# A change to a kernel

A Trainium2 kernel in raw Bass. Each change is traced through the code before it is run; then its result is given, and at the end why.

## The inputs

From the reference program:

~~~python
kernel_name = 'mk_seq_postln_d1_jaxref_r8_9094c1'
~~~

The reference program's inputs, by name, type and shape:

~~~text
L0_attn_x: float32 [2, 512, 512]
L0_attn_in_proj_w: float32 [18560, 512]
L0_attn_conv_w: float32 [10240, 1, 4]
L0_attn_conv_b: float32 [10240]
L0_attn_dt_bias: float32 [128]
L0_attn_A_log: float32 [128]
L0_attn_D: float32 [128]
L0_attn_norm_w: float32 [8192]
L0_attn_out_proj_w: float32 [512, 8192]
L0_ffn_lora_A: float32 [8, 16, 512]
L0_ffn_lora_B: float32 [8, 512, 16]
L0_ffn_W: float32 [512, 512]
L0_ffn_bias: float32 [512]
L0_ffn_lora_weights: float32 [8]
~~~

## The kernel

This version passes the check below. Parts that the changes do not touch are left out, as marked.

~~~python
import concourse.bass as bass
from concourse import mybir
from contextlib import ExitStack
F32 = mybir.dt.float32
F32R = mybir.dt.float32r
ALU = mybir.AluOpType
ACT = mybir.ActivationFunctionType
AX = mybir.AxisListType
P = 128
BATCH, SEQ, HID = 2, 512, 512
TOK = BATCH * SEQ
KC = HID // P
HEADS, HD, NST, GROUPS, TAPS = 128, 64, 128, 8, 4
INTER = HEADS * HD
CHUNKS = TOK // P
CPB = CHUNKS // BATCH
UNITS = 2 * GROUPS
UH = HEADS // UNITS
UT = UH * HD // P
GW = INTER // GROUPS
EPS = 1e-5
TILE_GATE, TILE_HS, TILE_B, TILE_C, TILE_DT = 0, INTER // P, 2 * INTER // P, 2 * INTER // P + GROUPS, 2 * INTER // P + 2 * GROUPS
WORK = [
# ... lines 24 to 29 left out
FIRST = [("DT", 0, (0, 1)), ("B", 0, (0, 1)), ("G0", 0, (0,)), ("C", 0, (0, 1)), ("G0", 1, (0,)), ("H", 0, (0, 1)),
         ("G0", 2, (0,)), ("H", 1, (0, 1)), ("G0", 3, (0,)), ("H", 2, (0, 1)), ("H", 3, (0, 1))]
class Tile:
    def __init__(self, kind, j, batches, n, item, e):
        self.kind, self.j, self.batches, self.n, self.item, self.e = kind, j, batches, n, item, e
def _tiles(work, e):
    out, n, item = [], 0, 0
    for step_e, chunk, (kind, j, batches) in work:
        out.append((step_e, chunk, Tile(kind, j, batches, n, item, step_e)))
        n, item = n + 1, item + len(batches)
    return out, n, item
_pro, PRE_TILES, PRE_ITEMS = _tiles([(1, 7, w) for w in FIRST], 1)
PROLOGUE = [t for _, _, t in _pro]
_all, GRP_TILES, GRP_ITEMS = _tiles([(e, c, w) for e in range(2) for c in range(8) for w in WORK[e][c]], 0)
STEP_TILES = [[[t for te, tc, t in _all if (te, tc) == (e, c)] for c in range(8)] for e in range(2)]
LOOP_TILES = [t for _, _, t in _all]
BANKS = 3
assert PRE_ITEMS % BANKS == 0 and GRP_ITEMS % BANKS == 0 and GRP_TILES % 2 == 0
WO_LOADS = {STEP_TILES[0][4][0].n: (0, 1, (0, 1, 2, 3)), STEP_TILES[1][4][0].n: (1, 0, (0, 1)), 2: (0, 0, (2, 3))}
def wait(eng, sem, value):
    if not (isinstance(value, int) and value <= 0):
        eng.wait_ge(sem, value)
def bcast(ap, at, n):
    dims = [list(d) for d in ap.ap]
    return bass.AP(tensor=ap.tensor, offset=ap.offset, ap=dims[:at] + [[0, n]] + dims[at:])
def mixer_ffn_kernel(nc, x_t, x_tok, w_t, unit_chan, group_chan, dt_bias, a_log, wo_t,
                     ffn_w, lora_a, lora_b, lora_w, ffn_bias, eye, upper, out):
    ctx = ExitStack()
    with ctx:
        def sb(name, shape, dt=F32):
            return ctx.enter_context(nc.sbuf_tensor(name, shape, dt))
        def sem(name):
            return ctx.enter_context(nc.semaphore(name))
        def pair(name):
            return [sem(f"{name}{i}") for i in range(2)]
        acum_d = nc.dram_tensor("acum_d", (HEADS, TOK), F32, kind="Internal").ap()
        eacum_d = nc.dram_tensor("eacum_d", (HEADS, TOK), F32, kind="Internal").ap()
        elast_d = nc.dram_tensor("elast_d", (HEADS, CHUNKS), F32, kind="Internal").ap()
        tok_d = nc.dram_tensor("tok_d", (P, UNITS, 3 * CHUNKS * UH), F32, kind="Internal").ap()
# ... lines 69 to 75 left out
        cb = sb("cb", [P, CHUNKS, P])
# ... lines 77 to 80 left out
        decay = sb("decay", [P, 2, UH, P])
# ... lines 82 to 93 left out
        tok = sb("tok", [P, 2, 3, CHUNKS, UH])
# ... lines 95 to 110 left out
        proj = [ctx.enter_context(nc.psum_tensor(f"proj{i}", [P, SEQ], F32)) for i in range(BANKS)]
        p_hid = ctx.enter_context(nc.psum_tensor("p_hid", [P, UH, HD], F32))
        p_yd = ctx.enter_context(nc.psum_tensor("p_yd", [P, UT, P], F32))
        p_st = ctx.enter_context(nc.psum_tensor("p_st", [P, 512], F32))
        p_out = ctx.enter_context(nc.psum_tensor("p_out", [P, HID], F32))
        p_misc = ctx.enter_context(nc.psum_tensor("p_misc", [P, 512], F32))
        x_loaded = [sem(f"x_loaded{k}") for k in range(KC)]
        cst_loaded, acc_loaded = sem("cst_loaded"), sem("acc_loaded")
        raw_loaded, wo_loaded, decay_loaded, eac_loaded = pair("raw_loaded"), [sem(f"wo_loaded{i}") for i in range(UT)], pair("decay_loaded"), pair("eac_loaded")
        unit_loaded, group_loaded = pair("unit_loaded"), sem("group_loaded")
        x_hi_ready, x_lo_ready = sem("x_hi_ready"), sem("x_lo_ready")
        w_hi_ready, w_lo_ready = sem("w_hi_ready"), sem("w_lo_ready")
        wo_hi_ready, wo_lo_ready = sem("wo_hi_ready"), sem("wo_lo_ready")
        proj_ready = sem("proj_ready")
        proj_free = [sem(f"proj_free{i}") for i in range(BANKS)]
        tap3_done, tap2_done, tap1_done = sem("tap3_done"), sem("tap2_done"), sem("tap1_done")
        hs_ready, b_ready, c_ready = sem("hs_ready"), sem("b_ready"), sem("c_ready")
        hid_ready, xdt_ready, xd_ready = sem("hid_ready"), sem("xdt_ready"), sem("xd_ready")
        cb_ready, cb_taken = sem("cb_ready"), sem("cb_taken")
        seg_ready, clamped, exp_ready, mix_ready = sem("seg_ready"), sem("clamped"), sem("exp_ready"), sem("mix_ready")
        yoff_ready, yoff_scaled = sem("yoff_ready"), sem("yoff_scaled")
        yd_ready, dskip_done, dh_ready, y_ready = sem("yd_ready"), sem("dskip_done"), sem("dh_ready"), sem("y_ready")
        gated, ghi_ready, glo_ready, sq_ready, sqs_ready = sem("gated"), sem("ghi_ready"), sem("glo_ready"), sem("sq_ready"), sem("sqs_ready")
        sqt_ready = sem("sqt_ready")
        st_ready, state_decayed, state_ready = sem("st_ready"), sem("state_decayed"), sem("state_ready")
        out_ready, half_saved, out_summed, out_added = sem("out_ready"), sem("half_saved"), sem("out_summed"), sem("out_added")
        var_ready, var_taken, rs_ready = sem("var_ready"), sem("var_taken"), sem("rs_ready")
        dve_pre, act_pre, pe_pre, pool_pre = sem("dve_pre"), sem("act_pre"), sem("pe_pre"), sem("pool_pre")
        acum_stored, toks_stored = sem("acum_stored"), sem("toks_stored")
        scanned, tok_laid, tok_here = sem("scanned"), sem("tok_laid"), sem("tok_here")
        bn_done, ln_stats, ln_rstd, ln_done = pair("bn_done"), pair("ln_stats"), pair("ln_rstd"), pair("ln_done")
        ln_shifted = sem("ln_shifted")
        ffn_loaded, coef_ready, stored = sem("ffn_loaded"), sem("coef_ready"), sem("stored")
        ln_turned, yt_copied, lora_mid, lora_copied, ffn_out, ffn_sum, biased = (
            sem("ln_turned"), sem("yt_copied"), sem("lora_mid"), sem("lora_copied"), sem("ffn_out"), sem("ffn_sum"),
# ... lines 146 to 148 left out
        tok_all = acc[:].rearrange("p a b -> p (a b)")[:, 0:3 * CHUNKS * HEADS].rearrange(
            "p (u q c h) -> p u q c h", u=UNITS, q=3, c=CHUNKS)
        ffn_ops = hs[:, 0, :, :].rearrange("p a b -> p (a b)")
        ffn_w_sb = ffn_ops[:, 0:KC * HID].rearrange("p (k n) -> p k n", k=KC)
# ... lines 153 to 157 left out
        G = GROUPS - 1
        FFN_BANK = lambda t: proj[1][:] if t < CPB or t % 2 == 0 else p_st[:]
        block = ctx.enter_context(nc.Block())
        def step(g, e, c):
            return g * 16 + (8 * e + c)
        def carried(g, e, c):
            return g * 12 + (6 * e + 3 * (c // CPB) + c % CPB)
        def updates(g, e, c):
            return g * 12 + (6 * e + 3 * (c // CPB) + min(c % CPB + 1, 3))
        def decays(g, e, c):
            return g * 8 + (4 * e + 2 * (c // CPB) + min(c % CPB, 2))
        def after(e, c):
            return (0, e, c + 1) if c < 7 else ((0, 1, 0) if e == 0 else (1, 0, 0))
        def tile_n(g, t):
            return t.n if g is None else g * GRP_TILES + (PRE_TILES + t.n)
        def item_n(g, t, i):
            return t.item + i if g is None else g * GRP_ITEMS + (PRE_ITEMS + t.item + i)
        def bank(t, i):
            return (t.item + i) % BANKS
        def bank_use(g, t, i):
            k = (t.item + i) // BANKS + 1
            return k if g is None else g * (GRP_ITEMS // BANKS) + (PRE_ITEMS // BANKS + k)
        def conv_n(g, t, i):
            if g is None:
                return sum(2 for s in PROLOGUE if s.kind in "BCH" and s.n < t.n) + i + 1
            before = sum(2 for s in LOOP_TILES if s.kind in "BCH" and s.n < t.n)
            return g * (2 * (2 * UT + 2)) + (2 * (UT + 2) + before + i + 1)
        def unit_of(g, t):
            if g is None:
                return 0
            return 2 * g + (t.e if t.kind == "G1" else t.e + 1)
        def uslot_of(t):
            return t.e if t.kind == "G1" else 1 - t.e
        def wslot(g, t):
            return (t.n if g is None else PRE_TILES + t.n) % 2
        def tiles_of(e, c, last):
            return [t for t in STEP_TILES[e][c] if not (last and e == 1 and t.kind != "G1")]
        def split_after(e, c, i, last):
            n = STEP_TILES[e][c][i].n + 2
            off, t = divmod(n, GRP_TILES)
            t = LOOP_TILES[t]
            if last and (off or (t.e == 1 and t.kind != "G1")):
                return None
            return off, t
        def groups(eng, body):
            body(0, False)
            with eng.Fori(1, GROUPS - 1) as g:
                body(g, False)
            body(GROUPS - 1, True)
        def raw_round(g, t):
            return t.n // 2 + 1 if g is None else g * (GRP_TILES // 2) + ((PRE_TILES + t.n) // 2 + 1)
        def wo_src(j):
            return wo_raw[:, j, :] if j < 2 else c_new[:, (j - 2) * HID:(j - 1) * HID]
        def chan_count(g, t):
            if g is None:
                return 16
            return 48 * g + (32 if t.e == 0 else 80)
        def free_w(eng, g, t):
            seq = PROLOGUE if g is None else LOOP_TILES
            k = t.n - 2
            if k >= 0:
                eng.wait_ge(proj_ready, item_n(g, seq[k], len(seq[k].batches) - 1) + 1)
            elif g is not None:
                if isinstance(g, int) and g == 0:
                    p = PROLOGUE[k]
                    eng.wait_ge(proj_ready, item_n(None, p, len(p.batches) - 1) + 1)
                else:
                    p = LOOP_TILES[k]
                    eng.wait_ge(proj_ready, item_n(g - 1, p, len(p.batches) - 1) + 1)
        def load_unit(q, u, slot):
            q.dma_start(tok[:, slot].rearrange("p a b c -> p (a b c)"),
                         tok_d[:, bass.ds(u, 1), :].rearrange("p o n -> p (o n)")).then_inc(unit_loaded[slot], 16)
            load_elast(q, u, slot)
        def load_elast(q, u, slot):
            src = elast_d[bass.ds(u * UH, UH), :].rearrange("a b -> (a b)")
            q.dma_start(elast[:, slot].rearrange("p a b -> p (a b)"),
                         bass.AP(tensor=src.tensor, offset=src.offset, ap=[[0, P], [1, UH * CHUNKS]])).then_inc(unit_loaded[slot], 16)
        def load_channels(q, u, slot):
            q.dma_start(uch[:, slot, :], unit_chan[bass.ds(u, 1)].rearrange("o p n -> p (o n)")).then_inc(unit_loaded[slot], 16)
        def load_group(q, g):
            q.dma_start(gch[:].rearrange("p a b -> p (a b)"),
                         group_chan[bass.ds(g, 1)].rearrange("o p n -> p (o n)")).then_inc(group_loaded, 16)
        def load_decay(q, g, e, c):
            wait(q, yd_ready, step(g, e, c) - 1)
            src = acum_d[bass.ds((2 * g + e) * UH, UH), c * P:(c + 1) * P]
            q.dma_start(decay[:, c % 2], bass.AP(tensor=src.tensor, offset=src.offset,
                                                  ap=[[0, P], [TOK, UH], [1, P]])).then_inc(decay_loaded[c % 2], 16)
        def load_eac(q, g, e, c):
            slot = (carried(0, e, c) - 1) % 2
            wait(q, dh_ready, step(g, e, c) - 1)
            for h2 in range(2):
                src = eacum_d[bass.ds((2 * g + e) * UH + h2, 1), c * P:(c + 1) * P]
                q.dma_start(eac[h2 * HD:(h2 + 1) * HD, slot],
                             bass.AP(tensor=src.tensor, offset=src.offset,
                                     ap=[[0, HD], [2 * TOK, UT], [1, P]])).then_inc(eac_loaded[slot], 16)
        @block.sync
        def _(sp):
            def load_w(g, t):
                n = tile_n(g, t) - 1
                if g is None and t.n < 2:
                    n = 0
                wait(sp, w_hi_ready, n)
                wait(sp, w_lo_ready, n)
                sp.dma_start(raw[:, wslot(g, t), :], w_src(g, t)).then_inc(raw_loaded[wslot(g, t)], 16)
            def load_wo(g, e, j):
                n = (2 * g + (e - 1)) * UT + (j + 1)
                wait(sp, wo_hi_ready, n)
                wait(sp, wo_lo_ready, n)
                sp.dma_start(wo_src(j), wo_t[bass.ds((2 * g + e) * UT + j, 1)].rearrange("o p n -> p (o n)")
                             ).then_inc(wo_loaded[j], 16)
            def w_src(g, t):
                if t.kind == "DT":
                    at = TILE_DT
                elif t.kind in "BC":
                    at = {"B": TILE_B, "C": TILE_C}[t.kind] + (0 if g is None else g + 1)
                else:
                    at = (TILE_HS if t.kind == "H" else TILE_GATE) + unit_of(g, t) * UT + t.j
                return w_t[bass.ds(at, 1)].rearrange("o p n -> p (o n)")
# ... lines 276 to 298 left out
            load_w(0, LOOP_TILES[0])
            sp.wait_ge(tok_laid, 6)
            sp.dma_start(tok_d.rearrange("p u n -> p (u n)"),
                         tok_all.rearrange("p u q c h -> p (u q c h)")).then_inc(toks_stored, 16)
            load_w(0, LOOP_TILES[1])
            sp.wait_ge(acum_stored, 48)
            for slot in range(2):
                sp.wait_ge(unit_loaded[slot], 16)
                load_elast(sp, slot, slot)
            load_eac(sp, 0, 0, 1)
            sp.wait_ge(toks_stored, 16)
            sp.wait_ge(tok_here, 1)
            sp.dma_start(acc[:], x_tok).then_inc(acc_loaded, 16)
            def body(g, last):
                for e in range(2):
                    for c in range(8):
                        for t in STEP_TILES[e][c]:
                            first = isinstance(g, int) and g == 0 and t.n < 2
                            if t in tiles_of(e, c, last) and not first:
                                load_w(g, t)
                            if t.n in WO_LOADS:
                                off, we, js = WO_LOADS[t.n]
                                if not (last and off):
                                    for j in js:
                                        load_wo(g + off, we, j)
            groups(sp, body)
            sp.wait_ge(gated, step(GROUPS - 1, 1, 0))
            for dst, src in ((ffn_w_sb, ffn_w), (lora_a_sb, lora_a), (lora_b_sb, lora_b),
                             (bias_sb, bass.AP(tensor=ffn_bias.tensor, offset=0, ap=[[0, P], [1, HID]])),
# ... lines 328 to 334 left out
        def _(pe):
# ... lines 336 to 351 left out
            def front(g, e, c):
                u = 2 * g + e
                wait(pe, xdt_ready, step(g, e, c))
                if c == 0 or c == CPB:
                    pe.wait_ge(hs_ready, 8 * u + 8)
                for j in range(UT):
                    mm = nc.tensor.transpose(p_hid[:, 2 * j:2 * j + 2, :].rearrange("p a b -> p (a b)"),
                                             hs[:, e, j, c * P:(c + 1) * P], ident[:])
                mm.then_inc(hid_ready, 1)
                if e == 0:
                    if c % CPB == 0:
                        pe.wait_ge(b_ready, 2 * g + 2)
                        pe.wait_ge(c_ready, 2 * g + 2)
                    wait(pe, cb_taken, 8 * g + c)
                    wait(pe, var_taken, 8 * g - 2 + min(c, 2))
                    cols = slice(c * P, (c + 1) * P)
                    nc.tensor.matmul(p_misc[:, 0:P], bT[:, cols], cT[:, cols], start=True, stop=True)
                    nc.tensor.transpose(p_misc[:, P:2 * P], bT[:, cols], ident[:]).then_inc(cb_ready, 1)
# ... lines 370 to 397 left out
            def to_tokens(n, src):
                banks = [p_hid[:].rearrange("p a b -> p (a b)"), p_yd[:].rearrange("p a b -> p (a b)")]
                for h in range(2):
                    wait(pe, tok_laid, n + h - 1)
                    for i in range(4):
                        mm = nc.tensor.transpose(banks[h][:, i * P:(i + 1) * P], src[:, (4 * h + i) * P:(4 * h + i + 1) * P], ident[:])
                    mm.then_inc(pe_pre, 1)
            def turn(t):
                pe.wait_ge(ln_done[0], t + 1)
                wait(pe, yt_copied, t)
                if t == 0:
                    for tile in LOOP_TILES:
                        if tile.kind == "G1" and tile.e == 1:
                            pe.wait_ge(proj_free[bank(tile, 0)], bank_use(G, tile, 0))
                for k in range(KC):
                    mm = nc.tensor.transpose(proj[0][:, k * P:(k + 1) * P], acc[:, t, k * P:(k + 1) * P], ident[:])
                mm.then_inc(ln_turned, 1)
            def lora_down(t):
                pe.wait_ge(ffn_loaded, 80)
                pe.wait_ge(yt_copied, t + 1)
                wait(pe, lora_copied, t)
                for k in range(KC):
                    mm = nc.tensor.matmul(proj[2][:, 0:P], lora_a_sb[:, k, :], yT(t)[:, k, :],
                                          start=(k == 0), stop=(k == KC - 1))
                mm.then_inc(lora_mid, 1)
            def ffn(t):
                if t == CPB + 1:
                    pe.wait_ge(yoff_scaled, carried(G, 1, 7))
                wait(pe, ffn_sum, t if t <= CPB else t - 1)
                for k in range(KC):
                    nc.tensor.matmul(FFN_BANK(t), yT(t)[:, k, :], ffn_w_sb[:, k, :], start=(k == 0), stop=False)
                pe.wait_ge(lora_copied, t + 1)
                pe.wait_ge(coef_ready, 1)
                nc.tensor.matmul(FFN_BANK(t), midT(t), lora_b_sb, start=False, stop=True).then_inc(ffn_out, 1)
# ... lines 432 to 443 left out
            for t in PROLOGUE[9:]:
                project(None, t)
            pe.wait_ge(tok_laid, 6)
            pe.wait_ge(pool_pre, 1)
            def body(g, last):
                for e in range(2):
                    for c in range(8):
# ... lines 451 to 464 left out
                        pe.wait_ge(xdt_ready, s + 1)
                        pe.wait_ge(mix_ready, s + 1)
                        wait(pe, y_ready, s)
                        for h in range(UH):
# ... lines 469 to 510 left out
        def _(act):
            def split_hi(g, t):
                s = wslot(g, t)
                act.wait_ge(raw_loaded[s], 16 * raw_round(g, t))
                free_w(act, g, t)
                nc.scalar.activation(w_hi[:, s].rearrange("p a b -> p (a b)"), raw[:, s, :], ACT.Copy).then_inc(w_hi_ready, 1)
            def drain_proj(g, t):
                for i, b in enumerate(t.batches):
                    act.wait_ge(proj_ready, item_n(g, t, i) + 1)
                    src = proj[bank(t, i)][:]
                    u, us = unit_of(g, t), uslot_of(t)
                    cols = slice(b * SEQ, (b + 1) * SEQ)
                    if t.kind in ("G0", "G1"):
                        wait(act, gated, 8 * u if t.kind == "G1" else 8 * u - 4)
                        nc.scalar.activation(gate[:, b, t.j, :], src, ACT.Silu).then_inc(proj_free[bank(t, i)], 1)
                        continue
                    if t.kind == "H":
                        wait(act, gated, 8 * u - 8)
                        dst, w, bias = hs[:, us, t.j, cols], conv_w(us, t.j, 3), conv_w(us, t.j, 4)
                        act.wait_ge(unit_loaded[us], chan_count(g, t))
                    else:
                        k = "BC".index(t.kind)
                        if t.kind == "C":
                            wait(act, c_ready, 0 if g is None else 2 * g + 2)
                            wait(act, wo_lo_ready, 0 if g is None else (2 * g + 2) * UT)
                        dst, w, bias = (bT, c_new)[k][:, cols], gch[:, k, 3:4], gch[:, k, 4:5]
                        act.wait_ge(group_loaded, 16 if g is None else 16 * g + 32)
                    nc.scalar.activation(dst, src, ACT.Identity, scale=w, bias=bias).then_inc(tap3_done, 1)
            def silus(g, tiles):
                for t in tiles:
                    for i, b in enumerate(t.batches):
                        cols = slice(b * SEQ, (b + 1) * SEQ)
                        act.wait_ge(proj_free[bank(t, i)], bank_use(g, t, i))
                        if t.kind == "H":
                            v = hs[:, uslot_of(t), t.j, cols]
                            nc.scalar.activation(v, v, ACT.Silu).then_inc(hs_ready, 1)
                        elif t.kind == "B":
                            nc.scalar.activation(bT[:, cols], bT[:, cols], ACT.Silu).then_inc(b_ready, 1)
                        else:
                            nc.scalar.activation(cT[:, cols], c_new[:, cols], ACT.Silu).then_inc(c_ready, 1)
            def lookahead(g, e, c, i, last):
                nxt = split_after(e, c, i, last)
                if nxt:
                    split_hi(g + nxt[0], nxt[1])
            def wo_split_hi(g, e, js):
                for j in js:
                    act.wait_ge(wo_loaded[j], 32 * g + 16 * (e + 1))
                    wait(act, out_ready, step(g, e, 0))
                    nc.scalar.activation(wo_hi[:, j, :], wo_src(j), ACT.Identity,
                                         scale=norm_w(e, j)).then_inc(wo_hi_ready, 1)
            shifted = [0]
            def normalize(w, t):
                act.wait_ge(ln_rstd[w], t + 1)
                nc.scalar.activation(acc[:, t, :], acc[:, t, :], ACT.Identity, bias=minus_mean[:, w]).then_inc(ln_shifted, 1)
                shifted[0] += 1
                act.wait_ge(ln_shifted, shifted[0])
                nc.scalar.activation(acc[:, t, :], acc[:, t, :], ACT.Identity, scale=rstd[:, w]).then_inc(ln_done[w], 1)
            def copy_turned(t):
                act.wait_ge(ln_turned, t + 1)
                wait(act, ffn_out, t - 1)
                nc.scalar.activation(yT(t), proj[0][:].rearrange("p (k l) -> p k l", k=KC),
                                     ACT.Copy).then_inc(yt_copied, 1)
            def copy_lora(t):
                act.wait_ge(lora_mid, t + 1)
                nc.scalar.activation(midT(t), proj[2][:, 0:P], ACT.Copy).then_inc(lora_copied, 1)
            def exps(g, e, c):
                act.wait_ge(clamped, step(g, e, c) + 1)
                nc.scalar.activation(decay[:, c % 2], decay[:, c % 2], ACT.Exp).then_inc(exp_ready, 1)
            def pre_tile(k):
                t = PROLOGUE[k]
                drain_proj(None, t)
                if k + 2 < PRE_TILES:
                    split_hi(None, PROLOGUE[k + 2])
                else:
                    split_hi(0, LOOP_TILES[k + 2 - PRE_TILES])
            def lay_tokens(n, q):
                banks = [p_hid[:].rearrange("p a b -> p (a b)"), p_yd[:].rearrange("p a b -> p (a b)")]
                for h in range(2):
                    act.wait_ge(pe_pre, 2 * n + h + 1)
                    nc.scalar.activation(tok_all[:, :, q, 4 * h:4 * h + 4, :].rearrange("p u c h -> p c u h"),
                                         banks[h].rearrange("p (c u h) -> p c u h", c=4, u=UNITS), ACT.Copy,
                                         scale=-1.0 if q == 0 else 1.0).then_inc(tok_laid, 1)
            for k in range(KC):
                act.wait_ge(x_loaded[k], 16)
                nc.scalar.activation(x_hi[:, k, :], x_raw[:, k, :], ACT.Copy).then_inc(x_hi_ready, 1)
                if k == 0:
                    split_hi(None, PROLOGUE[0])
            split_hi(None, PROLOGUE[1])
            act.wait_ge(cst_loaded, 64)
            nc.scalar.activation(small[:, 2:3], small[:, 1:2], ACT.Exp).then_inc(act_pre, 1)
            split_hi(None, PROLOGUE[2])
            for b in range(BATCH):
                act.wait_ge(proj_ready, b + 1)
                nc.scalar.activation(sc[0][:, b * SEQ:(b + 1) * SEQ], proj[b][:], ACT.Identity,
                                     bias=small[:, 0:1]).then_inc(proj_free[b], 1)
            act.wait_ge(dve_pre, 1)
            nc.scalar.activation(sc[2], sc[1], ACT.Exp).then_inc(act_pre, 1)
            act.wait_ge(act_pre, 2)
            act.wait_ge(pool_pre, 1)
            nc.scalar.activation(sc[3], sc[2], ACT.Identity, bias=ones[:]).then_inc(act_pre, 1)
            pre_tile(1)
            act.wait_ge(act_pre, 3)
# ... lines 613 to 626 left out
            for c in range(CHUNKS):
                ins = nc.scalar.activation(v[:, c, :], a[:, c, :], ACT.Exp, scale=-1.0, bias=a[:, c, P - 1:P])
            ins.then_inc(act_pre, 1)
            nc.scalar.activation(sc[3], sc[2], ACT.Exp).then_inc(act_pre, 1)
            lay_tokens(1, 0)
            pre_tile(8)
            lay_tokens(2, 2)
            act.wait_ge(tok_laid, 6)
            nc.scalar.activation(tok[:].rearrange("p s q c h -> p s (q c h)"),
                                 tok_all[:, 0:2].rearrange("p s q c h -> p s (q c h)"), ACT.Copy).then_inc(tok_here, 1)
            silus(None, [PROLOGUE[5]])
            pre_tile(9)
            silus(None, [PROLOGUE[7]])
            pre_tile(10)
            silus(None, [PROLOGUE[9]])
            exps(0, 0, 0)
            silus(None, [PROLOGUE[10]])
            act.wait_ge(acum_stored, 48)
            act.wait_ge(toks_stored, 16)
            def body(g, last):
                for e in range(2):
                    for c in range(8):
                        s = step(g, e, c)
                        off, ne, ncn = after(e, c)
                        tiles = tiles_of(e, c, last)
                        if e == 1 and c == 7 and not last:
                            act.wait_ge(yoff_ready, carried(g, 1, 7))
                            silus(g, [t for t in LOOP_TILES if t.kind == "C"])
                        if tiles:
                            drain_proj(g, tiles[0])
                            lookahead(g, e, c, 0, last)
                        if c == 1:
                            wo_split_hi(g, e, (2, 3))
                        if not (last and off):
                            exps(g + off, ne, ncn)
                        act.wait_ge(gated, s + 1)
                        wait(act, out_ready, s - 1)
                        nc.scalar.activation(g_hi[:, c % 2].rearrange("p a b -> p (a b)"), y[:].rearrange("p a b -> p (a b)"),
                                             ACT.Copy).then_inc(ghi_ready, 1)
                        wait(act, sqs_ready, s)
                        nc.scalar.activation(ysq[:], y[:], ACT.Square).then_inc(sq_ready, 1)
                        o2, e2, c2 = after(ne, ncn)
                        if not (last and off + o2):
                            load_decay(act, g + (off + o2), e2, c2)
                            if c2 % CPB:
                                load_eac(act, g + (off + o2), e2, c2)
# ... lines 673 to 675 left out
                        if e == 0 and c == 4 and not last:
                            act.wait_ge(tap1_done, conv_n(None, PROLOGUE[2], 1) if isinstance(g, int) and g == 0
                                        else conv_n(g - 1, [t for t in LOOP_TILES if t.kind == "C"][0], 1))
                            load_group(act, g + 1)
# ... lines 680 to 696 left out
                        if (e == 0 and c > 0) or (e == 1 and c == 0):
                            pc = c - 1 if e == 0 else 7
                            act.wait_ge(out_ready, step(g, 0, pc) + 1)
                            wait(act, out_added, 8 * g - 7 + pc)
                            nc.scalar.activation(half[:, pc, :], p_out[:], ACT.Copy).then_inc(half_saved, 1)
            groups(act, body)
            for t in range(5, CHUNKS):
                copy_turned(t)
                copy_lora(t)
        @block.gpsimd
        def _(pool):
            def split_lo(g, t):
                s = wslot(g, t)
                pool.wait_ge(w_hi_ready, tile_n(g, t) + 1)
                nc.gpsimd.tensor_tensor(w_lo[:, s].rearrange("p a b -> p (a b)"), raw[:, s, :],
                                        w_hi[:, s].rearrange("p a b -> p (a b)").bitcast(F32), ALU.subtract).then_inc(w_lo_ready, 1)
            def decay_hidden(g, e, c):
                if c % CPB == CPB - 1:
                    return
                pool.wait_ge(xdt_ready, step(g, e, c) + 1)
                wait(pool, st_ready, updates(g, e, c) - 1)
                nc.gpsimd.tensor_tensor(xd[:], xdt[:, c % 2], bcast(tok[:, e, 2, c, :], 2, HD), ALU.mult).then_inc(xd_ready, 1)
            def segsum(g, e, c):
                pool.wait_ge(decay_loaded[c % 2], 16 * (8 * g + (4 * e + c // 2 + 1)))
                if c == 0 and not (isinstance(g, int) and 2 * g + e == 0):
                    pool.wait_ge(unit_loaded[e], 48 * g + 32)
                nc.gpsimd.tensor_tensor(decay[:, c % 2], decay[:, c % 2], bcast(tok[:, e, 0, c, :], 2, P), ALU.add).then_inc(seg_ready, 1)
            def skip(g, e, c):
                if c == 0:
                    pool.wait_ge(hs_ready, 8 * (2 * g + e) + 8)
                nc.gpsimd.tensor_tensor(dh[:], hs[:, e, :, c * P:(c + 1) * P], bcast(d_skip(e), 2, P), ALU.mult
                                        ).then_inc(dskip_done if c % CPB else dh_ready, 1)
            nc.gpsimd.memset(ones[:], 1.0)
            nc.gpsimd.memset(minus_half[:], -0.5).then_inc(pool_pre, 1)
            pool.wait_ge(pool_pre, 1)
            for t in PROLOGUE:
                split_lo(None, t)
            pool.wait_ge(tok_here, 1)
            segsum(0, 0, 0)
            split_lo(0, LOOP_TILES[0])
            split_lo(0, LOOP_TILES[1])
            skip(0, 0, 0)
            decay_hidden(0, 0, 0)
            pool.wait_ge(unit_loaded[0], 32)
            def body(g, last):
                for e in range(2):
                    for c in range(8):
                        s = step(g, e, c)
                        off, ne, ncn = after(e, c)
                        if not (last and off):
                            segsum(g + off, ne, ncn)
                        if c % CPB:
                            pool.wait_ge(dskip_done, carried(g, e, c))
                            pool.wait_ge(yoff_scaled, carried(g, e, c))
                            nc.gpsimd.tensor_tensor(dh[:], dh[:], eac[:, (carried(0, e, c) - 1) % 2], ALU.add).then_inc(dh_ready, 1)
                        if c % CPB in (1, 2):
                            pool.wait_ge(yoff_ready, carried(g, e, c))
                            pool.wait_ge(state_ready, updates(g, e, c) - 1)
                            nc.gpsimd.tensor_tensor(state[:], state[:], bcast(elast[:, e, :, c], 2, HD), ALU.mult).then_inc(state_decayed, 1)
                        tiles = tiles_of(e, c, last)
                        for i, t in enumerate(tiles):
                            nxt = split_after(e, c, i, last)
                            if nxt:
                                split_lo(g + nxt[0], nxt[1])
                            if i == 0:
                                gate_y(g, e, c)
                                lagged_rms(g, e, c)
                                if not (last and off):
                                    skip(g + off, ne, ncn)
                                    decay_hidden(g + off, ne, ncn)
                        if not tiles:
                            gate_y(g, e, c)
                            lagged_rms(g, e, c)
                            if not (last and off):
                                skip(g + off, ne, ncn)
                                decay_hidden(g + off, ne, ncn)
                        if last and e == 1 and c >= 2:
                            rstd_of(0, c - 2)
# ... lines 775 to 778 left out
            def gate_y(g, e, c):
                pool.wait_ge(y_ready, step(g, e, c) + 1)
                if c == CPB:
                    for t in [t for t in LOOP_TILES if t.kind == "G1" and t.e == e]:
                        pool.wait_ge(proj_free[bank(t, 0)], bank_use(g, t, 0))
                elif c == 0:
                    tiles = [t for t in LOOP_TILES if t.kind == "G0" and t.e == 1 - e]
# ... lines 786 to 788 left out
                    for t in tiles:
                        pool.wait_ge(proj_free[bank(t, 0)], bank_use(gg, t, 0))
                nc.gpsimd.tensor_tensor(y[:], y[:], gate[:, c // CPB, :, (c % CPB) * P:(c % CPB + 1) * P],
                                        ALU.mult).then_inc(gated, 1)
            def inv_rms(g, c):
                pool.wait_ge(var_taken, 8 * g + c + 1)
                nc.gpsimd.tensor_tensor(rs[:, c:c + 1], var[:, c:c + 1], minus_half[:], ALU.pow).then_inc(rs_ready, 1)
            def lagged_rms(g, e, c):
                if e == 1 and c > 1:
                    inv_rms(g, c - 2)
                elif e == 0 and c < 2 and not (isinstance(g, int) and g == 0):
                    inv_rms(g - 1, 6 + c)
            def rstd_of(w, t):
                pool.wait_ge(ln_stats[w], t + 1)
                nc.gpsimd.tensor_tensor(rstd[:, w], mv[:, w, 1:2], minus_half[:], ALU.pow).then_inc(ln_rstd[w], 1)
            def add_bias(t):
                if t == 0:
                    pool.wait_ge(ffn_loaded, 80)
                pool.wait_ge(ln_turned, t + 1)
                nc.gpsimd.tensor_tensor(acc[:, t, :], acc[:, t, :], bias_sb, ALU.add).then_inc(biased, 1)
            groups(pool, body)
            inv_rms(G, 6)
# ... lines 811 to 823 left out
        def _(dve):
            def tap(g, t, i, shift):
                b = t.batches[i]
                src = proj[bank(t, i)]
                if t.kind == "H":
                    dst, w = hs[:, uslot_of(t), t.j, b * SEQ:(b + 1) * SEQ], conv_w(uslot_of(t), t.j, TAPS - 1 - shift)
                else:
                    x = "BC".index(t.kind)
                    dst, w = (bT, c_new)[x][:, b * SEQ:(b + 1) * SEQ], gch[:, x, TAPS - 1 - shift:TAPS - shift]
                before = {1: tap3_done, 2: tap2_done, 3: tap1_done}[shift]
                done = {1: tap2_done, 2: tap1_done, 3: proj_free[bank(t, i)]}[shift]
                dve.wait_ge(before, conv_n(g, t, i))
                nc.vector.scalar_tensor_tensor(out=dst[:, shift:], in0=src[:, :SEQ - shift], scalar=w,
                                               in1=dst[:, shift:], op0=ALU.mult, op1=ALU.add).then_inc(done, 1)
            def conv(g, t):
                for i in range(len(t.batches)):
                    for shift in (1, 2, 3):
                        tap(g, t, i, shift)
            def clamp(g, e, c):
                dve.wait_ge(seg_ready, step(g, e, c) + 1)
                nc.vector.tensor_scalar(decay[:, c % 2], decay[:, c % 2], 0.0, None, ALU.min).then_inc(clamped, 1)
            def front(g, e, c):
                dve.wait_ge(hid_ready, step(g, e, c) + 1)
                nc.vector.tensor_tensor(xdt[:, c % 2], p_hid[:], bcast(tok[:, e, 1, c, :], 2, HD), ALU.mult).then_inc(xdt_ready, 1)
                if e == 0:
                    dve.wait_ge(cb_ready, 8 * g + c + 1)
                    wait(dve, mix_ready, step(g, 0, c) - 8 + 1)
                    nc.vector.tensor_tensor(cb[:, c, :], p_misc[:, 0:P], tri[:], ALU.mult)
                    nc.vector.tensor_copy(b_tok[:, c, :], p_misc[:, P:2 * P]).then_inc(cb_taken, 1)
            def mix(g, e, c):
                dve.wait_ge(exp_ready, step(g, e, c) + 1)
                dve.wait_ge(cb_taken, 8 * g + (c + 1 if e == 0 else 8))
                nc.vector.tensor_tensor(decay[:, c % 2], decay[:, c % 2], bcast(cb[:, c, :], 1, UH), ALU.mult).then_inc(mix_ready, 1)
            def add_out(g, c):
                dve.wait_ge(out_ready, step(g, 1, c) + 1)
                dve.wait_ge(half_saved, 8 * g + c + 1)
                nc.vector.tensor_tensor(half[:, c, :], half[:, c, :], p_out[:], ALU.add).then_inc(out_summed, 1)
                dve.wait_ge(var_ready, 8 * g + c + 1)
                wait(dve, rs_ready, 8 * g + c)
                nc.vector.tensor_scalar(var[:, c:c + 1], p_misc[:, 2 * P:2 * P + 1], 1.0 / GW, EPS, ALU.mult, ALU.add).then_inc(var_taken, 1)
            def wo_split_lo(g, e, js):
                for j in js:
                    dve.wait_ge(wo_hi_ready, (2 * g + e) * UT + (j + 1))
                    nc.vector.scalar_tensor_tensor(out=wo_lo[:, j, :], in0=wo_src(j), scalar=norm_w(e, j),
                                                   in1=wo_hi[:, j, :].bitcast(F32), op0=ALU.mult, op1=ALU.subtract).then_inc(wo_lo_ready, 1)
            def add_normed(g, c):
                dve.wait_ge(rs_ready, 8 * g + c + 1)
                dve.wait_ge(out_summed, 8 * g + c + 1)
                wait(dve, out_added, 8 * g + c)
                nc.vector.scalar_tensor_tensor(out=acc[:, c, :], in0=half[:, c, :], scalar=rs[:, c:c + 1], in1=acc[:, c, :],
                                               op0=ALU.mult, op1=ALU.add).then_inc(out_added, 1)
            def ln_stats_1(w, t):
                if w == 0:
                    dve.wait_ge(out_added, 8 * G + t + 1)
                else:
                    dve.wait_ge(ffn_sum, t + 1)
                wait(dve, ln_done[w], t)
                wait(dve, bn_done[w], 2 * t)
                nc.vector.bn_stats(stats[:, w, :], acc[:, t, :]).then_inc(bn_done[w], 1)
            def ln_stats_2(w, t):
                dve.wait_ge(bn_done[w], 2 * t + 1)
                nc.vector.bn_aggr(mv[:, w, :], stats[:, w, :]).then_inc(bn_done[w], 1)
            def ln_stats_3(w, t):
                dve.wait_ge(bn_done[w], 2 * t + 2)
                nc.vector.tensor_scalar(minus_mean[:, w], mv[:, w, 0:1], -1.0, None, ALU.mult)
                nc.vector.tensor_scalar(mv[:, w, 1:2], mv[:, w, 1:2], EPS, None, ALU.add).then_inc(ln_stats[w], 1)
            def ln_begin(w, t):
                ln_stats_1(w, t)
                ln_stats_2(w, t)
                ln_stats_3(w, t)
            def ln_end(w, t):
                dve.wait_ge(ln_rstd[w], t + 1)
                nc.vector.tensor_scalar(acc[:, t, :], acc[:, t, :], mv[:, w, 0:1], rstd[:, w], ALU.subtract,
                                        ALU.mult).then_inc(ln_done[w], 1)
            def add_ffn(t):
                dve.wait_ge(biased, t + 1)
                dve.wait_ge(ffn_out, t + 1)
                nc.vector.tensor_tensor(acc[:, t, :], acc[:, t, :], FFN_BANK(t), ALU.add).then_inc(ffn_sum, 1)
            count = [0]
            def chain(ins):
                count[0] += 1
                ins.then_inc(dve_pre, 1)
                dve.wait_ge(dve_pre, count[0])
            pre_taps = iter([(t, i, shift) for t in PROLOGUE if t.kind in "BCH" for i in range(BATCH) for shift in (1, 2, 3)])
            def taps(n):
                for _ in range(n):
                    tap(None, *next(pre_taps))
# ... lines 911 to 913 left out
            for b in range(BATCH):
                dve.wait_ge(proj_free[b], 1)
            chain(nc.vector.scalar_tensor_tensor(out=sc[1], in0=sc[0], scalar=-1.0, in1=sc[0], op0=ALU.mult, op1=ALU.min))
            dve.wait_ge(act_pre, 3)
            chain(nc.vector.scalar_tensor_tensor(out=sc[5], in0=sc[3], scalar=1.0, in1=sc[2], op0=ALU.subtract, op1=ALU.subtract))
# ... lines 919 to 921 left out
            taps(1)
            chain(nc.vector.scalar_tensor_tensor(out=sc[5], in0=sc[0], scalar=0.0, in1=sc[6], op0=ALU.max, op1=ALU.add))
            taps(1)
            chain(nc.vector.tensor_scalar(sc[0], sc[5], 100.0, 0.0, ALU.min, ALU.max))
            taps(1)
            dve.wait_ge(act_pre, 1)
            chain(nc.vector.tensor_scalar(sc[1], sc[0], small[:, 2:3], -1.0, ALU.mult, ALU.mult))
            for k in range(7):
                taps((3, 1, 2, 2, 1, 0, 0)[k])
                d = 1 << k
                src = sc[1 + k % 2].rearrange("p (c l) -> p c l", c=CHUNKS)
                dst = sc[2 - k % 2].rearrange("p (c l) -> p c l", c=CHUNKS)
                chain(nc.vector.tensor_copy(dst[:, :, :d], src[:, :, :d]))
                ins = nc.vector.tensor_tensor(dst[:, :, d:], src[:, :, d:], src[:, :, :P - d], ALU.add)
                if k < 6:
                    chain(ins)
                else:
                    ins.then_inc(scanned, 1)
            taps(15)
            clamp(0, 0, 0)
            taps(3)
            front(0, 0, 0)
            mix(0, 0, 0)
            def body(g, last):
                for e in range(2):
                    for c in range(8):
                        s = step(g, e, c)
                        off, ne, ncn = after(e, c)
                        if c % CPB:
                            dve.wait_ge(yoff_ready, carried(g, e, c))
                            slot = (carried(0, e, c) - 1) % 2
                            dve.wait_ge(eac_loaded[slot], 32 * (6 * g + ((carried(0, e, c) - 1) // 2 + 1)))
                            nc.vector.tensor_tensor(eac[:, slot], p_st[:].rearrange("p (a b) -> p a b", a=UT), eac[:, slot],
                                                    ALU.mult).then_inc(yoff_scaled, 1)
                        tiles = [t for t in tiles_of(e, c, last) if t.kind in "BCH"]
                        more = not (last and off)
                        rest = tiles
                        if tiles and tiles[0] is STEP_TILES[e][c][0]:
                            rest = tiles[1:]
                        else:
                            tiles = []
                        if tiles:
                            tap(g, tiles[0], 0, 1)
                            tap(g, tiles[0], 0, 2)
                            if more:
                                clamp(g + off, ne, ncn)
                            tap(g, tiles[0], 0, 3)
                        if c == 1:
                            wo_split_lo(g, e, (0, 1))
                        dve.wait_ge(yd_ready, s + 1)
                        dve.wait_ge(dh_ready, s + 1)
                        wait(dve, ghi_ready, s)
                        wait(dve, sq_ready, s)
                        wait(dve, glo_ready, s)
                        nc.vector.tensor_tensor(y[:], p_yd[:], dh[:], ALU.add).then_inc(y_ready, 1)
                        if c % CPB != CPB - 1:
                            dve.wait_ge(st_ready, updates(g, e, c))
                            pst = p_st[:].rearrange("p (a b) -> p a b", a=UH)
                            if c % CPB:
                                dve.wait_ge(state_decayed, decays(g, e, c))
                                nc.vector.tensor_tensor(state[:], state[:], pst, ALU.add).then_inc(state_ready, 1)
                            else:
                                nc.vector.tensor_copy(state[:], pst).then_inc(state_ready, 1)
                        if c == 1:
                            wo_split_lo(g, e, (2, 3))
                        if tiles:
                            tap(g, tiles[0], 1, 1)
                        elif more:
                            clamp(g + off, ne, ncn)
                        if more:
                            front(g + off, ne, ncn)
                        if tiles:
                            tap(g, tiles[0], 1, 2)
                        if more:
                            mix(g + off, ne, ncn)
                        if tiles:
                            tap(g, tiles[0], 1, 3)
                        if isinstance(g, int) and g == 0 and (e, c) == (1, 2):
                            dve.wait_ge(acc_loaded, 16)
                        if e == 1 and c > 1:
                            add_normed(g, c - 2)
                        elif e == 0 and c < 2 and not (isinstance(g, int) and g == 0):
                            add_normed(g - 1, 6 + c)
                        ffn_step = last and e == 1
                        lns = [(w, c - (2, 5)[w]) for w in range(2) if ffn_step and c >= (2, 5)[w]]
                        if ffn_step and c == 3:
                            dve.wait_ge(ffn_loaded, 80)
                            nc.vector.tensor_scalar(lora_b_sb, lora_b_sb, lw[:], 2.0, ALU.mult, ALU.mult).then_inc(coef_ready, 1)
                        dve.wait_ge(ghi_ready, s + 1)
                        nc.vector.tensor_tensor(g_lo[:, c % 2].rearrange("p a b -> p (a b)"), y[:].rearrange("p a b -> p (a b)"),
# ... lines 1012 to 1016 left out
                        if e == 0:
                            wait(dve, var_ready, 8 * g - 7 + c)
                            nc.vector.tensor_reduce(sqs[:, c, :], sq_view, AX.X, ALU.add).then_inc(sqs_ready, 1)
                        else:
                            wait(dve, sqs_ready, s)
                            nc.vector.tensor_reduce(sqt[:], sq_view, AX.X, ALU.add).then_inc(sqt_ready, 1)
                            for ln in lns:
                                ln_stats_2(*ln)
                            dve.wait_ge(sqt_ready, 8 * g + c + 1)
                            nc.vector.tensor_tensor(sqs[:, c, :], sqs[:, c, :], sqt[:], ALU.add).then_inc(sqs_ready, 1)
                        for ln in lns:
                            ln_stats_3(*ln)
# ... lines 1029 to 1053 left out
def kernel(L0_attn_x, L0_attn_in_proj_w, L0_attn_conv_w, L0_attn_conv_b, L0_attn_dt_bias, L0_attn_A_log, L0_attn_D,
# ... lines 1055 to 1058 left out
    def lay(a):
        return np.ascontiguousarray(np.asarray(a))
# ... lines 1061 to 1086 left out
    ins = [nc.dram_tensor(k, a.shape, mybir.dt.from_np(a.dtype), kind="ExternalInput").ap() for k, a in arrays.items()]
    out = nc.dram_tensor("out", (CHUNKS, P, HID), F32, kind="ExternalOutput").ap()
# ... lines 1089 to 1092 left out
~~~

## The check

Each version is built for the chip and then run in the instruction-level simulator with its race detector on. The run must end, and the outputs must be finite and agree with the reference within bounds. A version can fail by a data race, a semaphore race, a deadlock, NaN or inf, wrong values, a read of memory that it has not written, or a refusal by the build. The simulator fills memory that was never written with NaN and refuses most reads of bytes that still belong to an earlier tile. The race detector takes semaphore waits and drains, with what follows from them, as order. Queue order serves between TensorE's matmuls and transposes, except in the row-tile case below; on another engine it does not order a compute instruction's write after an earlier compute instruction's read, whatever the distance. It also counts as data races, when nothing orders them, two engines on one PSUM bank and 32-partition quadrant, reads included; two matmuls from different row tiles of one tiling mode into one bank and quadrant; and two Pool instructions in which different Q7 cores both read or both write the same 16 partitions, the cores being counted from each operand's start partition. A wait on an engine's compute instruction covers its earlier compute instructions. Most reads of SBUF or PSUM bytes last written under another tensor's name are refused, padding included.

## Change 1, to the kernel above

~~~diff
--- before.py
+++ after.py
@@ -127,7 +127,7 @@
         hs_ready, b_ready, c_ready = sem("hs_ready"), sem("b_ready"), sem("c_ready")
         hid_ready, xdt_ready, xd_ready = sem("hid_ready"), sem("xdt_ready"), sem("xd_ready")
         cb_ready, cb_taken = sem("cb_ready"), sem("cb_taken")
-        seg_ready, clamped, exp_ready, mix_ready = sem("seg_ready"), sem("clamped"), sem("exp_ready"), sem("mix_ready")
+        exp_ready, mix_ready = sem("exp_ready"), sem("mix_ready")
         yoff_ready, yoff_scaled = sem("yoff_ready"), sem("yoff_scaled")
         yd_ready, dskip_done, dh_ready, y_ready = sem("yd_ready"), sem("dskip_done"), sem("dh_ready"), sem("y_ready")
         gated, ghi_ready, glo_ready, sq_ready, sqs_ready = sem("gated"), sem("ghi_ready"), sem("glo_ready"), sem("sq_ready"), sem("sqs_ready")
@@ -574,8 +574,12 @@
                 act.wait_ge(lora_mid, t + 1)
                 nc.scalar.activation(midT(t), proj[2][:, 0:P], ACT.Copy).then_inc(lora_copied, 1)
             def exps(g, e, c):
-                act.wait_ge(clamped, step(g, e, c) + 1)
-                nc.scalar.activation(decay[:, c % 2], decay[:, c % 2], ACT.Exp).then_inc(exp_ready, 1)
+                act.wait_ge(decay_loaded[c % 2], 16 * (8 * g + (4 * e + c // 2 + 1)))
+                if c == 0 and not (isinstance(g, int) and 2 * g + e == 0):
+                    act.wait_ge(unit_loaded[e], 48 * g + 32)
+                for h in range(UH):
+                    ins = nc.scalar.activation(decay[:, c % 2, h, :], decay[:, c % 2, h, :], ACT.Exp, bias=tok[:, e, 0, c, h:h + 1])
+                ins.then_inc(exp_ready, 1)
             def pre_tile(k):
                 t = PROLOGUE[k]
                 drain_proj(None, t)
@@ -639,6 +643,7 @@
             silus(None, [PROLOGUE[7]])
             pre_tile(10)
             silus(None, [PROLOGUE[9]])
+            act.wait_ge(tok_here, 1)
             exps(0, 0, 0)
             silus(None, [PROLOGUE[10]])
             act.wait_ge(acum_stored, 48)
@@ -716,11 +721,6 @@
                 pool.wait_ge(xdt_ready, step(g, e, c) + 1)
                 wait(pool, st_ready, updates(g, e, c) - 1)
                 nc.gpsimd.tensor_tensor(xd[:], xdt[:, c % 2], bcast(tok[:, e, 2, c, :], 2, HD), ALU.mult).then_inc(xd_ready, 1)
-            def segsum(g, e, c):
-                pool.wait_ge(decay_loaded[c % 2], 16 * (8 * g + (4 * e + c // 2 + 1)))
-                if c == 0 and not (isinstance(g, int) and 2 * g + e == 0):
-                    pool.wait_ge(unit_loaded[e], 48 * g + 32)
-                nc.gpsimd.tensor_tensor(decay[:, c % 2], decay[:, c % 2], bcast(tok[:, e, 0, c, :], 2, P), ALU.add).then_inc(seg_ready, 1)
             def skip(g, e, c):
                 if c == 0:
                     pool.wait_ge(hs_ready, 8 * (2 * g + e) + 8)
@@ -732,7 +732,6 @@
             for t in PROLOGUE:
                 split_lo(None, t)
             pool.wait_ge(tok_here, 1)
-            segsum(0, 0, 0)
             split_lo(0, LOOP_TILES[0])
             split_lo(0, LOOP_TILES[1])
             skip(0, 0, 0)
@@ -743,8 +742,6 @@
                     for c in range(8):
                         s = step(g, e, c)
                         off, ne, ncn = after(e, c)
-                        if not (last and off):
-                            segsum(g + off, ne, ncn)
                         if c % CPB:
                             pool.wait_ge(dskip_done, carried(g, e, c))
                             pool.wait_ge(yoff_scaled, carried(g, e, c))
@@ -839,9 +836,6 @@
                 for i in range(len(t.batches)):
                     for shift in (1, 2, 3):
                         tap(g, t, i, shift)
-            def clamp(g, e, c):
-                dve.wait_ge(seg_ready, step(g, e, c) + 1)
-                nc.vector.tensor_scalar(decay[:, c % 2], decay[:, c % 2], 0.0, None, ALU.min).then_inc(clamped, 1)
             def front(g, e, c):
                 dve.wait_ge(hid_ready, step(g, e, c) + 1)
                 nc.vector.tensor_tensor(xdt[:, c % 2], p_hid[:], bcast(tok[:, e, 1, c, :], 2, HD), ALU.mult).then_inc(xdt_ready, 1)
@@ -853,7 +847,8 @@
             def mix(g, e, c):
                 dve.wait_ge(exp_ready, step(g, e, c) + 1)
                 dve.wait_ge(cb_taken, 8 * g + (c + 1 if e == 0 else 8))
-                nc.vector.tensor_tensor(decay[:, c % 2], decay[:, c % 2], bcast(cb[:, c, :], 1, UH), ALU.mult).then_inc(mix_ready, 1)
+                nc.vector.scalar_tensor_tensor(out=decay[:, c % 2], in0=decay[:, c % 2], scalar=1.0, in1=bcast(cb[:, c, :], 1, UH),
+                                               op0=ALU.min, op1=ALU.mult).then_inc(mix_ready, 1)
             def add_out(g, c):
                 dve.wait_ge(out_ready, step(g, 1, c) + 1)
                 dve.wait_ge(half_saved, 8 * g + c + 1)
@@ -938,7 +933,6 @@
                 else:
                     ins.then_inc(scanned, 1)
             taps(15)
-            clamp(0, 0, 0)
             taps(3)
             front(0, 0, 0)
             mix(0, 0, 0)
@@ -963,8 +957,6 @@
                         if tiles:
                             tap(g, tiles[0], 0, 1)
                             tap(g, tiles[0], 0, 2)
-                            if more:
-                                clamp(g + off, ne, ncn)
                             tap(g, tiles[0], 0, 3)
                         if c == 1:
                             wo_split_lo(g, e, (0, 1))
@@ -986,8 +978,6 @@
                             wo_split_lo(g, e, (2, 3))
                         if tiles:
                             tap(g, tiles[0], 1, 1)
-                        elif more:
-                            clamp(g + off, ne, ncn)
                         if more:
                             front(g + off, ne, ncn)
                         if tiles:
~~~

### Trace

1. Hunks, in order.
- Semaphore line: `seg_ready` and `clamped` are dropped; `exp_ready` and `mix_ready` stay.
- `exps`: now waits `decay_loaded[c % 2]`, plus `unit_loaded[e]` at c=0 beyond unit 0. It issues UH activations, each on `decay[:, c % 2, h, :]`, with bias `tok[:, e, 0, c, h:h + 1]`. The last one increments `exp_ready`.
- ACT prologue: `act.wait_ge(tok_here, 1)` before `exps(0, 0, 0)`.
- Pool: `segsum` and its two calls are removed.
- DVE: `clamp` and its three calls are removed.
- `mix`: becomes `scalar_tensor_tensor` with min against 1.0, then multiply by `cb`.

2. Operands. UH = 128 // 16 = 8. Each activation sees [128,128] in and out, in place, and a [128,1] fp32 bias. The Trainium skill gives ACTIVATE as `func(scale * in + bias)` with per-partition bias pointers, so this is legal. In `mix`, in0 and out are [128,8,128] and in1 is `bcast(cb[:, c, :], 1, UH)`, also [128,8,128]. All are in SBUF and the scalar is an immediate. No space is added.

3. Does each exp see its loaded bytes? Slot 0 at (0,0,0) waits 16*(0+0+0+1)=16. Step (0,1,3) on slot 1 waits 16*(4+1+1)=96. Step (7,1,7) waits 16*(56+4+3+1)=1024. These are the values `segsum` used. `load_decay` for step s+2 waits `yd_ready` at s+1, so PE has consumed step s. That consumption follows `mix_ready`, which follows `exp_ready`. The DMA reuse of a slot is therefore ordered after the exps. Only the last of the eight increments, and a wait on it covers the earlier seven.

4. Is `tok` ready for ACT? The prologue copy on ACT fills both slots and increments `tok_here`; the added wait closes the same-engine read after write, which a queue position alone would not. For a later unit, `48 * g + 32` is the full count: 32 from the initial elast and channel loads, then 48 per reload. At (0,1,0) it is 32 on slot 1; at (1,0,0) it is 80 on slot 0. Both match the old Pool wait.

5. Did Pool's removed `unit_loaded` wait protect other reads? `decay_hidden` reads `tok[:, e, 2, c, :]`, and the state multiply reads `elast`. In `skip` at c=0 Pool still waits `hs_ready` at 8u+8. Those hs tiles come through `drain_proj`, which waits `chan_count`. For t.e=0, unit 2g+1 needs 48g+32; for t.e=1, unit 2g+2 needs 48g+80, which is 48(g+1)+32. Both are the full counts, so the tok and elast loads have landed. For unit 0, `pool.wait_ge(unit_loaded[0], 32)` remains. Closed for Pool.

6. Does DVE `front` lose its cover, since `clamp` used to imply `unit_loaded`? `front` waits `hid_ready`. PE's `front` waits `hs_ready` at 8u+8 when c is 0, so the same chain reaches DVE. For unit 0, the last `hs_ready` increment, `silus(None, [PROLOGUE[10]])`, follows the tok copy on ACT. Closed.

7. Did `clamp` also order DVE's xdt write after Pool's read? `front` for step s+1 overwrites the slot that `decay_hidden(s-1)` read during Pool's body for s-2. DVE has already passed `dve.wait_ge(dh_ready, s + 1)`. That increment is issued by Pool in body s, or by `skip(s)` in body s-1, both after the read. Closed.

8. Could ACT now run ahead of DVE? After `exps`, its next waits are `gated` at s+1 and `out_ready`. `gated` follows `y_ready(s)`, which covers all of DVE's step s-1. Nothing stands between `exps` and that wait. The tok reload is in left-out lines.

9. Deadlock. Beyond step 1, `exps` of step s+1 waits on a load issued in an earlier ACT step. Formerly ACT waited on the same load through Pool and DVE, so no new cycle appears. In the prologue, the clamped wait had the same `decay_loaded` beneath it.

10. What values does Exp receive now? Formerly `tensor_scalar(..., 0.0, None, ALU.min)` ran before `ACT.Exp`, so exp gave at most 1. `lay_tokens` stores quantity 0 with scale -1.0, so bias is -acum[s] per partition and the argument is acum[l] - acum[s]. acum is a running sum over 128 tokens of dt times -exp(a_log), and so it falls along l. Below the diagonal mask (l < s) the argument is positive, at most the whole chunk's drop.

11. How large? dt is a softplus clipped to 0..100. The inputs' distribution is not printed. With dt near 0.7 and exp(a_log)=1, l=0, s=127 gives about 89, at the fp32 exp limit of about 88.7. Any head with a larger rate goes far beyond it; a rate of 16 gives about 1400. The Trainium skill describes a high saturation cubic and a +Inf special result, nothing that bounds exp near 1. So `decay` would then hold inf after ACT.

12. Does inf reach the output? `op0=ALU.min` with 1.0 gives 1, then the product with `cb`, zeroed there by `tri`, gives 0. There is no inf times 0, so final values match the old ones: min(exp(x),1) equals exp(min(x,0)). The output stays finite. The failure class, however, also covers inf that turns up on the way, and the activation itself writes it.

13. Weighing. Synchronisation, counts and operand rules close. The riskiest newly exposed access is `front`'s tok read, closed by PE's `pe.wait_ge(hs_ready, 8 * u + 8)`. What remains is Exp on unclamped positive differences, expected to overflow in masked entries as early as `exps(0, 0, 0)`, before `mix` can clip. The forecast is inf on the way. A pass remains possible if the drawn rates are small, or if only final outputs are tested for finiteness.

Verdict before the run: it produces NaN or inf (chance of passing: 41 in 100).

### Result

The version produced NaN or inf.

~~~text
NonfiniteError: dt.float32@decay_set:[[2048, 128], [1, 128]]_acted has 2304 nonfinite elements, 14.0625%
~~~

## Trying a fix

Steps 10 to 12 found it: positive arguments below the diagonal reach Exp before `op0=ALU.min`. The `[[2048, 128], [1, 128]]` access is one head's slice, 16384 elements; 2304 nonfinite are its 14.0625%. The bound must precede Exp, which ACT itself can supply without Pool or DVE.

~~~diff
--- before.py
+++ after.py
@@ -128,5 +128,5 @@
         hid_ready, xdt_ready, xd_ready = sem("hid_ready"), sem("xdt_ready"), sem("xd_ready")
         cb_ready, cb_taken = sem("cb_ready"), sem("cb_taken")
-        exp_ready, mix_ready = sem("exp_ready"), sem("mix_ready")
+        seg_ready, clamped, exp_ready, mix_ready = sem("seg_ready"), sem("clamped"), sem("exp_ready"), sem("mix_ready")
         yoff_ready, yoff_scaled = sem("yoff_ready"), sem("yoff_scaled")
         yd_ready, dskip_done, dh_ready, y_ready = sem("yd_ready"), sem("dskip_done"), sem("dh_ready"), sem("y_ready")
@@ -579,6 +579,10 @@
                     act.wait_ge(unit_loaded[e], 48 * g + 32)
                 for h in range(UH):
-                    ins = nc.scalar.activation(decay[:, c % 2, h, :], decay[:, c % 2, h, :], ACT.Exp, bias=tok[:, e, 0, c, h:h + 1])
-                ins.then_inc(exp_ready, 1)
+                    ins = nc.scalar.activation(decay[:, c % 2, h, :], decay[:, c % 2, h, :], ACT.Identity, bias=tok[:, e, 0, c, h:h + 1])
+                ins.then_inc(seg_ready, 1)
+                act.wait_ge(seg_ready, step(g, e, c) + 1)
+                nc.scalar.activation(decay[:, c % 2], decay[:, c % 2], ACT.Relu, scale=-1.0).then_inc(clamped, 1)
+                act.wait_ge(clamped, step(g, e, c) + 1)
+                nc.scalar.activation(decay[:, c % 2], decay[:, c % 2], ACT.Exp, scale=-1.0).then_inc(exp_ready, 1)
             def pre_tile(k):
                 t = PROLOGUE[k]
~~~

Relu of the negated difference, negated again by Exp's scale, gives min(x, 0), so Exp stays near or below 1. Each in-place pass waits for the one before, and `seg_ready` and `clamped` rise once a step, matching `step(g, e, c) + 1`. No space is added and Pool and DVE stay relieved. Remaining risk: an order that the removed `segsum` or `clamp` gave to a left-out line. The early stop could have hidden that, but steps 5 to 9 make it small. Chance of passing: 86 in 100.

The patched version passed the check.

The run confirms that the patched version ends, stays finite and agrees with the reference; it was not run on a chip. The patch cures the fault, since Exp no longer gets a positive argument. It gives up the fold of the add and Exp into one pass: ACT now issues ten activations a step instead of eight, with two waits on itself. The `op0=ALU.min` left in `mix` looks needless.

## Why change 1 failed

The rule comes from the check, which fails a version by NaN or inf; the message shows that this covers a value written on the way. Before the change, `clamp` applied `0.0, None, ALU.min` ahead of `ACT.Exp`, so no positive argument reached it.

On a chip (not run) the code's arithmetic points to unharmed outputs in the failing version: min makes inf or a huge value 1, and the mask in `cb` should zero it.

The trace in hindsight. Steps 10 to 12 decided it. Recounted, 0.7 × 127 is 88.9, and the waits 16, 96 and 1024 hold.

Step 11 rested on guessed dt and rates, and the first result settles that they are large enough. Step 13's doubt whether only final outputs are tested is settled too: the message names an intermediate `decay` write. Step 12 took the contents of `tri` from its use, since its load is left out. Step 8 left the tok reload's order open. The patched version passed with the reload untouched, but there ACT waits on `seg_ready` after the bias reads, so the pass does not test the reload against the failing version's order. No second fault showed.

To carry over. When a clamp before an exponential is moved behind it, check the sign and size of the raw argument, masked positions included: a later min can restore the value but not undo an inf that the check sees in between.
